# Rotary attention between two expert-routing layers, with normalisation, over eight batches

A Trainium2 kernel in raw Bass, and a series of changes to it. Each change is traced through the code, then its result is given.

Each engine runs its own instruction stream, written by functions such as `scalar_program` and `vector_program`, and counting semaphores alone order the streams. Batches of 1024 tokens are first normalised, routed and scattered into `buf_d[0]`, and `experts(0)` runs eight experts over blocks of `CAP` rows. Attention then runs in `NS` steps: TensorE makes scores and weighted values, ScalarE takes exponentials into `PB`, and each half of a unit gathers in PSUM bank `V_BANK` until it is copied to `YU` and counted in `pv_out`. Side generators interleave projection, second routing and settling with these steps, and `experts(1)` closes the kernel. Matrix operands are split into a rounded part and a remainder, for example `BHR` and `BLR`, so that products keep close to float32 accuracy.

## The inputs

The reference program's inputs, by name, type and shape:

~~~text
L0_attn_x: float32 [8, 1024, 256]
L0_attn_wq: float32 [256, 256]
L0_attn_wk: float32 [256, 256]
L0_attn_wv: float32 [256, 256]
L0_attn_wproj: float32 [256, 256]
L0_attn_g_rms: float32 [16]
L0_ffn_w_switch: float32 [256, 8]
L0_ffn_b_switch: float32 [8]
L0_ffn_w1: float32 [8, 256, 1024]
L0_ffn_b1: float32 [8, 1024]
L0_ffn_w2: float32 [8, 1024, 256]
L0_ffn_b2: float32 [8, 256]
~~~

## The kernel

This version passes the check below. Parts that the changes do not touch are left out, as marked.

~~~python
import numpy as np
import concourse.bass as bass
from concourse import mybir
from collections import namedtuple
from contextlib import ExitStack
F32 = mybir.dt.float32
F32R = mybir.dt.float32r
BF16 = mybir.dt.bfloat16
I32 = mybir.dt.int32
ALU = mybir.AluOpType
ACT = mybir.ActivationFunctionType
AX = mybir.AxisListType
D = 256
H = 16
HD = 16
SEQ = 1024
NE = 8
HID = 1024
EPS = 1e-5
PIECE_Q = (0, 0, 1)
PIECE_K = (0, 1, 0)
ROWS_S, ROWS_ST = 49, 51
ROW, SENT = 516, 260
XC, SCC, TKC, MUC, RSC = 256, 512, 513, 514, 515
RELU_DVE = (3, 6)
UNIT = 16
BATCH = 64
LAG = 20
LATE = 2
HEADS, HEADS_ALONE = (1, 3, 0, 2), (0, 1, 2, 3)
RECIP = 21
EARLY = 12
XT_AT = (9, 10, 11, 12)
QK_AT = (16, 18, 20, 22, 24, 26, 28, 30)
ROOT_AT = (24, 32)
VALUES_AT = (52, 54, 56, 57)
PIECES = ((29, 0, 0), (31, 0, 1), (37, 0, 2), (39, 0, 3), (41, 1, 0), (43, 1, 1), (45, 1, 2), (47, 1, 3))
PIECES_0 = ((40, 0, 0), (41, 0, 2), (42, 1, 0), (43, 1, 2), (0, 1, 1), (1, 1, 3), (2, 0, 1), (4, 0, 3))
BEGIN = {1: 4, 2: 55, **{b: BATCH * (b - 1) - EARLY for b in range(3, 8)}}
PROJ_AT = (32, 33, 34, 35, 36, 37, 38, 39)
Way = namedtuple("Way", "stats mean inverse bias normal transposes turned logits logits_out back shift exp softmax "
                        "onehot count counted slots own settle scatter")
FIRST = (
# ... lines 44 to 76 left out
FIRST_END = 242
LEAVE = 43
LATER = Way(stats=[LEAVE - 8 + i for i in range(8)], mean=LEAVE, inverse=LEAVE, bias=LEAVE,
            normal=[LEAVE + 1 + i for i in range(4)], transposes=[LEAVE + t for t in (3, 4, 6, 8)],
            turned=[LEAVE + t for t in (3, 4, 6, 8)], logits=LEAVE + 10, logits_out=LEAVE + 10, back=LEAVE + 11,
            shift=LEAVE + 12, exp=LEAVE + 13, softmax=LEAVE + 14, onehot=LEAVE + 16, count=LEAVE + 19,
            counted=LEAVE + 19, slots=LEAVE + 20, own=LEAVE + 18,
            settle=[LEAVE + 23 + i for i in range(4)], scatter=[LEAVE + 27 + i for i in range(8)])
LAST = LEAVE + 35
AGAIN = (1, 48, 30, 2, 22, 6, 9)
AGAIN_AT = {17: 7, 18: 7, 19: 7, 20: 5}
RING = (4, 5, 6)
V_BANK = 7
RING_ALONE = (4, 5, 6, 1, 2, 3)
PRE, POST = 6, 7
class Own:
    def __init__(self, sem):
        self.sem, self.n = sem, 0
    def out(self, inst):
        inst.then_inc(self.sem, 1)
        self.n += 1
    def wait(self, e):
        e.wait_ge(self.sem, self.n)
class Side:
    def __init__(self):
        self.live = []
    def begin(self, base, gen):
        at = next(gen, None)
        if at is not None:
            self.live.append([base, base + at, gen])
    def run(self, n):
        for s in self.live:
            while s[1] is not None and s[1] <= n:
                at = next(s[2], None)
                s[1] = None if at is None else s[0] + at
        self.live = [s for s in self.live if s[1] is not None]
def way_of(c, NB):
    return LATER if c >= NB else FIRST[c]
def values_at(b, g):
    return VALUES_AT[g] - (4 if b == 2 else 0) if b else BATCH - 5 + g
def pieces(b, first=0, count=8):
    table = PIECES if b else PIECES_0
    for k in range(first, first + count):
        at, hf, j = table[k]
        yield k, at, hf, j, sum(p[1] == hf for p in table[:k])
def prepare(side, n, b, pre_x, split, values=None):
    side.begin(n, pre_x(b))
    side.begin(n, split(b) if b else split(b, 0, 4))
    if values is not None:
        for g in range(4):
            side.begin(n, values(b, g))
def build_program(nc, NB, x_in, wqkv, wproj, gq, wsw, bsw, w1, b1, w2, b2, cst, out):
    T = NB * SEQ
    NT = T // 128
    CAP = T // (2 * NE)
    CT = CAP // 128
    SLOTS = NE * CAP
    NU = NB * 4
    NS = NU * UNIT
    buf_d = [nc.dram_tensor(f"buf{i}", (SLOTS, SENT), F32, kind="Internal").ap() for i in range(2)]
    x2_d = nc.dram_tensor("x2d", (T, D), F32, kind="Internal").ap()
    after_d = [x2_d, out]
    rs_d = [nc.dram_tensor(f"rs{i}", (4, SEQ), F32, kind="Internal").ap() for i in range(2)]
    qs_d = [nc.dram_tensor(f"qs{i}", (2, 2 * D, SEQ), F32, kind="Internal").ap() for i in range(2)]
    ctx = ExitStack()
    with ctx:
        def sb(name, shape, dt=F32):
            return ctx.enter_context(nc.sbuf_tensor(name, shape, dt))
        def sem(name):
            return ctx.enter_context(nc.semaphore(name))
        def sems(name, n):
            return [sem(f"{name}{i}") for i in range(n)]
        QX = sb("QX", [128, 8, ROW])
        XTH = sb("XTH", [128, 2, SEQ], F32R)
# ... lines 151 to 153 left out
        XTP = nc.alloc_sbuf_tensor_at("XTP", [128, 2, SEQ], F32, offset=xt_at)
        XTL = nc.alloc_sbuf_tensor_at("XTL", [128, 2, SEQ], F32R, offset=xt_at)
        LT = sb("LT", [128, 256])
        CST = sb("CST", [128, 256 + NT + 64 + 64 + 128])
        CC = CST[:, 0:128].rearrange("p (t d) -> p t d", t=8)
        SS_ = CST[:, 128:256].rearrange("p (t d) -> p t d", t=8)
        TOK = CST[:, 256:256 + NT]
        o = 256 + NT
        DESC = CST[:, o:o + 64].rearrange("p (t e) -> p t e", e=8)
        ECAP = CST[:, o + 64:o + 128].rearrange("p (t e) -> p t e", e=8)
        IDN = CST[:, o + 128:o + 256]
        TRI = sb("TRI", [128, 128], BF16)
        ONES = sb("ONES", [128, 128], BF16)
        NEGH = sb("NEGH", [128, 32])
        GQ = sb("GQ", [128, 2, 16])
        TA = sb("TA", [128, 8, 2, 16])
        TB = sb("TB", [128, 8, 2, 16])
        WQH = sb("WQH", [128, 2, 768], F32R)
# ... lines 172 to 174 left out
        WQKV = nc.alloc_sbuf_tensor_at("WQKV", [128, 2, 768], F32, offset=wq_at)
        WQL = nc.alloc_sbuf_tensor_at("WQL", [128, 2, 768], F32R, offset=wq_at)
        WP = sb("WP", [128, 2, D])
        WSW = sb("WSW", [128, 2, 32])
        BSW = sb("BSW", [128, NE])
        B1 = sb("B1", [128, NE, 8])
        ST6 = sb("ST6", [128, 3, 8, 6])
        MV = sb("MV", [128, 3, 8, 2])
        VE = sb("VE", [128, 3, 8])
        SM = [sb(f"SM{i}", [128, 11, 64]) for i in range(2)]
        OHB = sb("OHB", [128, 3, 8, 8], BF16)
        CB = sb("CB", [128, 8], BF16)
        CF = sb("CF", [128, 2, 8])
        IDX = sb("IDX", [128, 2, NT], I32)
        NMX = sb("NMX", [128, 2, 32])
        MT = sb("MT", [32, 2, 2, 128], F32R)
        MR = sb("MR", [32, 2, 128])
        RS = sb("RS", [128, 3, 8])
        NB_ = sb("NB", [128, 3, 8])
        AB = sb("AB", [128, 2, 2, 8])
        RQ = sb("RQ", [128, 2, 128])
        RY = sb("RY", [128, 2, 128])
        RT = sb("RT", [128, 2, 128])
        RC = sb("RC", [128, 2, 32])
# ... lines 199 to 203 left out
        def put(name, shape, dt=F32, here=None):
            off = at[0] if here is None else here
            n = int(np.prod(shape[1:])) * (2 if dt == BF16 else 4) // 4
            if here is None:
                at[0] += n
            assert off + n <= words, (name, off, n)
            return nc.alloc_sbuf_tensor_at(name, shape, dt, offset=arena_at + 4 * off)
        def put2(name, shape):
            here = at[0]
            return put(name, shape), put(name + "R", shape, F32R, here=here)
        QK = put("QK", [128, 3, 512])
        T3 = put("T3", [128, 512])
        SQ = put("SQ", [128, 512])
        qr_at = at[0]
        QR = put("QR", [128, 8, 512])
        PX = put("PX", [128, 8, 256], here=qr_at + 2048)
        HI = put("HI", [128, 2, 512], F32R)
        R1, LO = put2("R1", [128, 2, 512])
        V17 = [put(f"V17{i}", [128, 8, H, 17]) for i in range(2)]
        QF = [put(f"QF{i}", [128, 2048], F32R) for i in range(3)]
        KF = [put(f"KF{i}", [128, 2048], F32R) for i in range(3)]
        PB = [put(f"PB{i}", [128, 2048]) for i in range(3)]
        YU = put("YU", [128, 2, 512])
        YT = put("YT", [128, 2, 1024])
        SB = put("SB", [128, 1024])
# ... lines 229 to 233 left out
        ZW = 4 * SENT
        ZT = put("ZT", [128, ZW])
        TRIF = put("TRIF", [128, 128])
        ONESF = put("ONESF", [128, 128])
        nx_at = at[0]
        HL, HLR = put2("HL", [128, 8, CAP])
        HHR = put("HHR", [128, 8, CAP], F32R)
        BL, BLR = put2("BL", [128, 2, CAP])
        BHR = put("BHR", [128, 2, CAP], F32R)
        BUF = [put(f"BUF{i}", [128, CT, SENT]) for i in range(3)]
        XB = put("XB", [128, CT, D])
        YO = [put(f"YO{i}", [128, CT, D]) for i in range(2)]
        B2 = put("B2", [128, NE, D])
        SIX = put("SIX", [128, NE, CT], I32)
        at[0] = nx_at
        xbuf = [QX] + [put(f"NX{i}", [128, 8, ROW]) for i in range(4)]
        SM += [put("SM2", [128, 11, 64])]
        XTP2 = put("XTP2", [128, 2, SEQ])
        PS = ctx.enter_context(nc.psum_tensor("PS", [128, 8, 512], F32))
        ld_cst, ld_par, ld_gq, ld_big, ld_b2 = sem("ld_cst"), sem("ld_par"), sem("ld_gq"), sem("ld_big"), sem("ld_b2")
        ld_tri = sem("ld_tri")
        ld_x, ld_px, ld_qx = sems("ld_x", NB), sem("ld_px"), sem("ld_qx")
        ld_w, ld_buf = sems("ld_w", 2), sems("ld_buf", 3)
        zeroed = sems("zeroed", 2)
        scat, st_x, st_o, st_y = sems("scat", 8), sems("st_x", NB), sems("st_o", 4), sems("st_y", 2)
        st_q, ld_u, ld_m = sems("st_q", 2), sems("ld_u", 3), sems("ld_m", 3)
        set_z, set_up, set_act = sem("set_z"), sem("set_up"), sem("set_act")
        ln_dev, ln_x0 = sem("ln_dev"), sem("ln_x0")
        ln_ve, ln_rs, ln_xn = sem("ln_ve"), sem("ln_rs"), sem("ln_xn")
# ... lines 263 to 286 left out
        def xtq_bank(c, g):
            return g if c < NB else place["xtq", 4 * c + g]
        def lg_bank(c):
            return 4 + c % 2 if c < NB else place["lg", c]
        def lt_bank(c):
            return 7 if c < NB else place["lt", c]
        def cum_bank(c):
            return 6 if c < NB else place["cum", c]
        def xtq(c, g):
            return (XTP2 if c < NB and c % 2 else XTP)[:, :, g * 256:(g + 1) * 256]
        def heads(j):
            return HEADS if j < NS - LAG else HEADS_ALONE
        def batch_x(c):
            return xbuf[c % 5] if c < NB else QX
        def h_evicted(X, c8):
            n = sum(i in RELU_DVE for i in range(c8 + 1))
            if c8 in RELU_DVE:
                return h_dve, len(RELU_DVE) * X + n
            return h_act, (8 - len(RELU_DVE)) * X + c8 + 1 - n
        def rows(dram, b):
            return dram[b * SEQ:(b + 1) * SEQ, :].rearrange("(t p) d -> p t d", p=128)
        zw = SLOTS * SENT // 128 // ZW
        def sync_program(e):
            def zero(i, z):
                e.dma_start(buf_d[i].rearrange("(p z r) d -> z p (r d)", p=128, z=zw)[z], ZT[:, :]).then_inc(zeroed[i], 16)
            def load_w(X):
                k, x = X % 2, X % NE
                if X >= 2:
                    e.wait_ge(l2_full, 4 * (X - 1))
                e.dma_start(W1[k][:, :, :], w1[x].rearrange("(c p) n -> p c n", p=128)).then_inc(ld_w[k], 16)
                e.dma_start(W2[k][:, :, :], w2[x].rearrange("(k p) n -> p k n", p=128)).then_inc(ld_w[k], 16)
            def load_buf(X):
                ph, x = divmod(X, NE)
                if x >= 3:
                    e.wait_ge(yo_done, 4 * (X - 2))
                e.dma_start(BUF[x % 3][:, :, :],
                            buf_d[ph][x * CAP:(x + 1) * CAP, :].rearrange("(c p) d -> p c d", p=128)
                            ).then_inc(ld_buf[x % 3], 16)
            def experts(ph):
                for i in range(8):
                    e.wait_ge(scat[i], 16 * NB * (ph + 1))
                if ph:
                    e.wait_ge(pv_out, 2 * NU)
                    e.wait_ge(pj_full, 8 * NB)
                for x in range(3):
                    load_buf(NE * ph + x)
                e.dma_start(B2[:, :, :], b2.partition_broadcast(128)).then_inc(ld_b2, 16)
                for x in range(NE):
                    X = NE * ph + x
                    if x + 2 < NE:
                        load_w(X + 2)
# ... lines 338 to 342 left out
            def store_x(c):
                e.wait_ge(settled, 8 * c + 8)
                e.dma_start(rows(after_d[c // NB], c % NB), batch_x(c)[:, :, 0:D]).then_inc(st_x[c] if c < NB else st_o[c % 4], 16)
            def load_px(b):
                if b:
                    e.wait_ge(sp_full, 8 * b if b > 1 else 6)
                e.dma_start(PX[:, :, :], rows(x2_d, b)).then_inc(ld_px, 16)
            def stores(b, first=0, count=8):
                for k, at, hf, j, m in pieces(b, first, count):
# ... lines 352 to 356 left out
                    for pc, src in enumerate((HI, LO)):
                        e.dma_start(qs_d[b % 2][pc, j * 128:(j + 1) * 128, hf * 512:(hf + 1) * 512],
                                    src[:, k % 2, :].bitcast(F32)).then_inc(st_q[k % 2], 16)
            def load_unit(u):
                b, hq = divmod(u, 4)
# ... lines 362 to 376 left out
            def load_max(u):
                e.wait_ge(mt_out, u + 1)
                for pc in range(2):
                    for ab in range(2):
                        row = 64 * ab + ROWS_S + pc
                        e.dma_start(QF[u % 3][row:row + 1, :].bitcast(F32).rearrange("q (a n) -> q a n", n=128),
                                    MT[16 * ab:16 * ab + 16, u % 2, pc, :].bitcast(F32)).then_inc(ld_m[u % 3], 16)
            def gather(u):
                b, hq = divmod(u, 4)
                q, half = divmod(u, 2)
                e.wait_ge(pv_out, 2 * u + 2)
                if hq == 0 and b:
                    e.wait_ge(pj_full, 8 * b)
                if u >= 2:
                    e.wait_ge(st_rc[u % 2], 16 * (u // 2))
                for h in range(4):
                    e.dma_start(RC[32 * h:32 * h + 32, u % 2, :],
                                YU[32 * h + 16:32 * h + 17, :, :].rearrange("q t (i x) -> q (t i) x", x=32)
                                ).then_inc(ld_rc, 16)
                for h in range(4):
                    row = 64 * half + 16 * h
                    e.dma_start(YT[row:row + 16, hq // 2, :].rearrange("p (t n) -> p t n", t=2),
                                YU[32 * h:32 * h + 16, :, :]).then_inc(ld_y, 16)
            def spread(u):
                q, half = divmod(u, 2)
# ... lines 402 to 410 left out
            def load_qx(b):
                if b:
                    e.wait_ge(st_o[(b - 1) % 4], 16 * ((b - 1) // 4 + 1))
                    for i in range(8):
                        e.wait_ge(scat[i], 16 * (NB + b))
                e.dma_start(QX[:, :, XC:XC + D], rows(x2_d, b)).then_inc(ld_qx, 16)
# ... lines 417 to 435 left out
            def after(b):
                yield 16
                load_qx(b)
                yield LEAVE + 28
                store_x(NB + b)
            def load_x(c):
                e.dma_start(batch_x(c)[:, :, XC:XC + D], rows(x_in, c)).then_inc(ld_x[c], 16)
# ... lines 443 to 510 left out
        def tensor_program(e):
            busy = {}
            def take(bank):
                if bank in busy:
                    e.wait_ge(*busy[bank])
            def transposes(bank, blocks):
                for j, block in enumerate(blocks):
                    m = e.transpose(PS[:, bank, j * 128:(j + 1) * 128], block, IDN)
                return m
            ringed, banks = [0], list(RING)
            def ring(kind, i):
                bank = place[kind, i] = banks[ringed[0] % len(banks)]
                ringed[0] += 1
                return bank
# ... lines 525 to 574 left out
            def experts(ph):
                def gathered(X):
                    for g in range(0, CT, 2):
                        bank = PRE + g // 2
                        e.wait_ge(xb_done, 4 * X + g + 2)
                        take(bank)
                        transposes(bank, [XB[:, g + i, c * 128:(c + 1) * 128] for c in range(2) for i in range(2)]
                                   ).then_inc(bt_full, 1)
                        busy[bank] = (bt_out, 2 * X + g // 2 + 1)
                for bank in range(8):
                    take(bank)
                for i in range(8):
                    e.wait_ge(scat[i], 16 * NB * (ph + 1))
                again(AGAIN[4])
                gathered(NE * ph)
                again(AGAIN[5])
                for x in range(NE):
                    X = NE * ph + x
                    k = x % 2
                    e.wait_ge(w1_lo, 4 * X + 4)
                    e.wait_ge(bt_lo, 2 * X + 2)
                    for c8 in range(8):
                        bank = c8 % 2
# ... lines 598 to 639 left out
            def projected(y, t, lo, hi):
                for c in range(2):
                    for x, w in ((XTL, WQH), (XTH, WQL), (XTH, WQH)):
                        m = e.matmul(y, x[:, c, t * 128:(t + 1) * 128], w[:, c, lo:hi],
                                     start=(c == 0 and x is XTL), stop=(c == 1 and x is XTH and w is WQH))
                return m
            def split(b, first=0, count=8):
                for k, at, hf, j, m in pieces(b, first, count):
                    yield at
                    e.wait_ge(rope_out[hf], 4 * b + 4)
                    bank = ring("split", 8 * b + k)
                    take(bank)
                    transposes(bank, [QR[:, 4 * hf + i, j * 128:(j + 1) * 128] for i in range(4)]).then_inc(sp_full, 1)
                    busy[bank] = (sp_raw, 8 * b + k + 1)
# ... lines 654 to 673 left out
            def maxima(u):
                yield 16
                e.wait_ge(s_max, 32 * u + 32)
                bank = ring("mt", u)
                take(bank)
                e.transpose(PS[0:32, bank, 0:128], NMX[:, u % 2, :], IDN).then_inc(mt_full, 1)
                busy[bank] = (mt_hi, u + 1)
# ... lines 681 to 720 left out
            def again(times, bank=0):
                for i in range(times):
                    e.matmul(PS[:, bank, :], ONES[:, :], ONES[:, :].unsqueeze(1).to_broadcast([128, 4, 128]),
                             start=True, stop=True)
# ... lines 725 to 792 left out
            e.wait_ge(e_out, 64 * NU)
            e.wait_ge(pv_out, 2 * NU)
            experts(1)
        def scalar_program(e):
            def normalized(xx, dev, k, rs, n, xn, when, count=8):
                src, dst = xx
                for i in range(count):
                    yield when[i // 2]
                    if i == 0:
                        e.wait_ge(rs, n + 1)
                    e.activation(dst(i), src(i), ACT.Identity, scale=dev(i), bias=NB_[:, k, i:i + 1]
                                 ).then_inc(xn, 1)
            def routed_x(c):
                xx, k, k3 = batch_x(c), c % 2 if c < NB else 1, c % 3 if c < NB else 1
                way = way_of(c, NB)
                src, dst = lambda i: xx[:, i, XC:XC + D], lambda i: xx[:, i, 0:D]
                dev = (lambda i: xx[:, i, RSC:RSC + 1]) if c < NB else lambda i: RS[:, k3, i:i + 1]
                if c < NB or c == 2 * NB - 1:
                    yield from normalized((src, dst), dev, k3, ln_rs, c, ln_xn, way.normal, 8 if c else 4)
                for i in range(8):
                    yield way.settle[i // 2]
                    if i == 0:
                        e.wait_ge(rt_ab, c + 1)
                    e.activation(dst(i), src(i), ACT.Identity, scale=AB[:, k, 0, i:i + 1], bias=AB[:, k, 1, i:i + 1]
                                 ).then_inc(settled, 1)
            def turned(c):
                way = way_of(c, NB)
                for g in range(4):
                    yield way.turned[g]
                    e.wait_ge(xtq_full, 4 * c + g + 1)
                    if 2 <= c < NB and g == 0:
                        e.wait_ge(lg_full, c - 1)
                    e.copy(xtq(c, g), PS[:, xtq_bank(c, g), :].rearrange("p (a n) -> p a n", a=2)).then_inc(xtq_out, 1)
            def route(c):
                way = way_of(c, NB)
# ... lines 828 to 830 left out
                if c:
                    e.wait_ge(lt_full, c)
                e.copy(LT[:, :], PS[:, lg_bank(c), 0:256]).then_inc(lg_out, 1)
                yield way.exp
                e.wait_ge(rt_sub, c + 1)
                e.activation(SM[k][:, 2, :], SM[k][:, 1, :], ACT.Exp).then_inc(rt_exp, 1)
                yield way.counted
                e.wait_ge(cum_full, c + 1)
                e.copy(SM[k][:, 5, :], PS[:, cum_bank(c), 0:64]).then_inc(cum_out, 1)
            def split_w1(X):
                k = X % 2
                e.wait_ge(ld_w[k], 32 * (X // 2 + 1))
                if X:
                    e.wait_ge(l1_full, 8 * X)
                for n in range(4):
                    c, h = divmod(n, 2)
                    e.copy(W1H[:, c, h * 512:h * 512 + 512], W1[k][:, c, h * 512:h * 512 + 512]).then_inc(w1_hi, 1)
            def split_w2(X):
                k = X % 2
                e.wait_ge(ld_w[k], 32 * (X // 2 + 1))
                if X >= 2:
                    e.wait_ge(l2_full, 4 * (X - 1))
                for n in range(4):
                    e.copy(W2H[k][:, 2 * n:2 * n + 2, :], W2[k][:, 2 * n:2 * n + 2, :]).then_inc(w2_hi, 1)
            def experts(ph):
                def gathered(X):
                    if X:
                        e.wait_ge(l1_full, 8 * X)
                    for g in range(0, CT, 2):
                        cols = slice(g * 128, (g + 2) * 128)
                        e.wait_ge(bt_full, 2 * X + g // 2 + 1)
                        e.copy(BL[:, :, cols], PS[:, PRE + g // 2, :].rearrange("p (a n) -> p a n", a=2)
                               ).then_inc(bt_out, 1)
                        e.wait_ge(bt_out, 2 * X + g // 2 + 1)
                        e.copy(BHR[:, :, cols], BL[:, :, cols]).then_inc(bt_hi, 1)
                gathered(NE * ph)
                for x in range(NE):
                    X = NE * ph + x
                    if X:
                        e.wait_ge(l2_full, 4 * X)
                    for c8 in range(8):
                        e.wait_ge(l1_full, 8 * X + c8 + 1)
# ... lines 873 to 875 left out
                        e.wait_ge(*h_evicted(X, c8))
                        e.copy(HHR[:, c8, :], HL[:, c8, :]).then_inc(h_hi, 1)
                    if x + 1 < NE:
                        gathered(X + 1)
                        split_w1(X + 1)
                        split_w2(X + 1)
            def pre_x(b):
                if b == 0:
                    yield from normalized([lambda i: PX[:, i, :]] * 2, lambda i: RS[:, 0, i:i + 1], 0, pn_rs, b, pn_xn, [6 + i for i in range(4)])
                for g in range(4):
# ... lines 886 to 888 left out
                    e.copy(XTH[:, :, g * 256:(g + 1) * 256], src)
                    e.copy(XTP[:, :, g * 256:(g + 1) * 256], src).then_inc(xt_raw, 1)
                for t in range(8):
                    yield QK_AT[t]
# ... lines 893 to 895 left out
                    if n >= 3:
                        e.wait_ge(rope_free, n - 2)
                    e.copy(QK[:, n % 3, :], PS[:, bank, :]).then_inc(qk_out, 1)
                    if n:
                        e.wait_ge(sq_sum, n)
                    e.activation(SQ[:, :], PS[:, bank, :], ACT.Square).then_inc(qk_sq, 1)
            def split(b, first=0, count=8):
                for k, at, hf, j, m in pieces(b, first, count):
                    n = 8 * b + k
                    yield at
                    e.wait_ge(sp_full, n + 1)
                    if n >= 2:
                        e.wait_ge(st_q[n % 2], 32 * (n // 2))
                    e.copy(HI[:, n % 2, :], PS[:, place["split", n], :])
                    e.copy(R1[:, n % 2, :], PS[:, place["split", n], :]).then_inc(sp_raw, 1)
            def values(b, g):
                yield values_at(b, g)
                e.wait_ge(v_full, 4 * b + g + 1)
                if g == 0:
                    e.wait_ge(set_up, 2)
                    if b >= 2:
                        e.wait_ge(pv_full, 64 * (b - 1))
                e.copy(V17[b % 2][:, 2 * g:2 * g + 2, :, 0:16],
                       PS[:, place["v", 4 * b + g], :].rearrange("p (t h d) -> p t h d", t=2, h=H)).then_inc(v_out, 1)
            def post(b):
                for t in range(8):
                    yield PROJ_AT[t]
                    e.wait_ge(pj_full, 8 * b + t + 1)
                    if t == 0 and b:
                        e.wait_ge(st_o[(b - 1) % 4], 16 * ((b - 1) // 4 + 1))
                    e.copy(QX[:, t, 0:D], PS[:, place["pj", 8 * b + t], 0:256]).then_inc(pj_out, 1)
            def maxima(u):
                yield 16
                e.wait_ge(mt_full, u + 1)
                if u >= 2:
                    e.wait_ge(ld_m[(u - 2) % 3], 64 * ((u - 2) // 3 + 1))
                e.copy(MT[:, u % 2, 0, :], PS[0:32, place["mt", u], 0:128])
                e.copy(MR[:, u % 2, :], PS[0:32, place["mt", u], 0:128]).then_inc(mt_hi, 1)
            def exponential(j, i):
                h, tile = heads(j)[i], 4 * j + i
                e.wait_ge(e_full, tile + 1)
                if j >= 3 and i == 0:
                    e.wait_ge(pv_full, j - 2)
                e.activation(PB[j % 3][:, h * 512:(h + 1) * 512], PS[:, place["e", tile], :], ACT.Exp
                             ).then_inc(e_out, 1)
            def weighed(j):
                u, r = divmod(j, UNIT)
                th, sbk = divmod(r, 8)
                if sbk == 7:
                    e.wait_ge(pv_full, j + 1)
                    if u:
                        e.wait_ge(ld_y, 64 * u)
                        e.wait_ge(ld_rc, 64 * u)
                    e.copy(YU[:, th, :], PS[:, V_BANK, :]).then_inc(pv_out, 1)
            e.wait_ge(set_z, 1)
            e.activation(LT[:, 0:1], ZT[:, 0:1], ACT.Exp)
# ... lines 952 to 963 left out
            e.wait_ge(ld_big, 48)
            e.copy(WQH[:, :, :], WQKV[:, :, :]).then_inc(wq_hi, 1)
            for k in range(NB):
                e.wait_ge(st_x[k], 16)
# ... lines 968 to 975 left out
            def ones():
                for k in range(3):
                    for t in (QF[k], KF[k]):
                        e.copy(t[32:64, :], ONES[32:64, 0:1].to_broadcast([32, 2048]))
                        e.copy(t[96:128, :], ONES[96:128, 0:1].to_broadcast([32, 2048])).then_inc(set_act, 1)
                    yield BATCH - 1
            side.begin(0, ones())
# ... lines 983 to 985 left out
            for n in range(NS + LAST):
# ... lines 987 to 999 left out
                    side.begin(n, maxima(n // UNIT))
                j = n - LAG
                on = 0 <= j < NS
                if on:
                    for i in range(3):
                        exponential(j, i)
                if 0 <= j - LATE < NS:
                    weighed(j - LATE)
                if on:
                    exponential(j, 3)
                side.run(n)
                if n == NS + LAG + LATE:
                    e.wait_ge(pv_full, 16 * NU)
                    split_w1(NE)
                    split_w2(NE)
# ... lines 1015 to 1019 left out
        def vector_program(e):
            own = own_v
            def moments(k, src, at_stats, at_mean, here, ve, mean=None):
                for i in range(8):
                    yield at_stats[i]
# ... lines 1025 to 1033 left out
                if mean is not None:
                    e.tensor_copy(mean, MV[:, k, :, 0])
                e.tensor_scalar(VE[:, k, :], MV[:, k, :, 1], EPS, None, ALU.add).then_inc(ve, 1)
            def route(c):
                ph, b = divmod(c, NB)
                k = c % (3 if c < NB else 2)
                xx, way = batch_x(c), way_of(c, NB)
                def here(i):
                    if c < NB:
                        if i == 0:
                            e.wait_ge(ld_x[c], 16)
                            if c >= 3:
                                e.wait_ge(ln_dev, c - 2)
                    elif i % 2 == 0:
                        e.wait_ge(res_out, 4 * b + i // 2 + 1)
                src = lambda i: xx[:, i, XC:XC + D]
                yield from moments(c % 3 if c < NB else 1, src, way.stats, way.mean, here, ln_ve, xx[:, :, MUC])
                if c < NB:
# ... lines 1052 to 1056 left out
                    if c == 0:
                        for i in range(4, 8):
                            e.tensor_scalar(xx[:, i, 0:D], src(i), MV[:, k3, i, 0:1], xx[:, i, RSC:RSC + 1],
                                            ALU.subtract, ALU.mult).then_inc(ln_x0, 1)
                v = lambda j: SM[k][:, j, :].rearrange("p (t e) -> p t e", e=8)
                s8 = lambda j: SM[k][:, 9, j * 8:j * 8 + 8]
# ... lines 1063 to 1067 left out
                e.tensor_tensor(
                    v(0).rearrange("p (g j) e -> p j g e", j=2),
                    PS[:, lt_bank(c), 0:256].rearrange("p (j g x) -> p j g x", j=2, g=4)[:, :, :, 0:NE],
                    BSW[:, :].unsqueeze(1).unsqueeze(1).to_broadcast([128, 2, 4, 8]), ALU.add).then_inc(lt_out, 1)
                e.wait_ge(lt_out, c + 1)
                own.out(e.tensor_reduce(s8(0), v(0), AX.X, ALU.max))
                own.wait(e)
                e.tensor_tensor(v(1), v(0), bc(s8(0)), ALU.subtract).then_inc(rt_sub, 1)
                yield way.softmax
                e.wait_ge(rt_exp, c + 1)
# ... lines 1078 to 1087 left out
                own.wait(e)
                e.scalar_tensor_tensor(xx[:, :, SCC], s8(3), 0.5, s8(4), ALU.mult, ALU.mult).then_inc(rt_sc, 1)
                e.tensor_scalar(xx[:, :, TKC], TOK[:, b * 8:b * 8 + 8], -1.0, float(SLOTS + T), ALU.mult, ALU.add)
                yield way.onehot
# ... lines 1092 to 1128 left out
                own.out(e.tensor_tensor(t8(2), t8(1), t8(0), ALU.mult))
                yield later(way.slots, 3)
                own.wait(e)
                own.out(e.tensor_tensor(t8(3), t8(2), s8(7), ALU.add))
                own.wait(e)
                e.tensor_copy(IDX[:, ph, b * 8:b * 8 + 8], t8(3)).then_inc(rt_idx, 1)
                if c < NB:
                    yield way.own
                    if c >= 2:
                        e.wait_ge(settled, 8 * (c - 1))
                    e.wait_ge(rt_sc, c + 1)
                    e.wait_ge(ln_rs, c + 1)
                    own.out(e.tensor_tensor(AB[:, c % 2, 0, :], xx[:, :, SCC], xx[:, :, RSC], ALU.mult))
                    own.out(e.tensor_tensor(AB[:, c % 2, 1, :], xx[:, :, SCC], NB_[:, k3, :], ALU.mult))
                    own.wait(e)
                    e.tensor_scalar(AB[:, c % 2, 0, :], AB[:, c % 2, 0, :], 1.0, None, ALU.add).then_inc(rt_ab, 1)
            def split_w1(X):
                k = X % 2
                for n in range(4):
                    c, h = divmod(n, 2)
                    part = slice(h * 512, h * 512 + 512)
                    e.wait_ge(w1_hi, 4 * X + n + 1)
                    e.tensor_tensor(W1L[k][:, c, part], W1[k][:, c, part], W1H[:, c, part].bitcast(F32), ALU.subtract
                                    ).then_inc(w1_lo, 1)
            def split_w2(X):
                k = X % 2
                for n in range(4):
                    part = slice(2 * n, 2 * n + 2)
                    e.wait_ge(w2_hi, 4 * X + n + 1)
                    e.tensor_tensor(W2L[k][:, part, :], W2[k][:, part, :], W2H[k][:, part, :].bitcast(F32),
                                    ALU.subtract).then_inc(w2_lo, 1)
            def experts(ph):
                def gathered(X):
                    for g in range(0, CT, 2):
                        cols = slice(g * 128, (g + 2) * 128)
                        e.wait_ge(bt_hi, 2 * X + g // 2 + 1)
                        e.tensor_tensor(BLR[:, :, cols], BL[:, :, cols], BHR[:, :, cols].bitcast(F32), ALU.subtract
                                        ).then_inc(bt_lo, 1)
                e.wait_ge(ld_buf[0], 16 * (3 * ph + 1))
                for g in range(CT):
                    e.tensor_scalar(XB[:, g, :], BUF[0][:, g, 0:D], BUF[0][:, g, MUC - XC:MUC - XC + 1],
                                    BUF[0][:, g, RSC - XC:RSC - XC + 1], ALU.subtract, ALU.mult).then_inc(xb_done, 1)
                gathered(NE * ph)
                for x in range(NE):
                    X = NE * ph + x
                    k, q = x % 2, x % 3
                    for c8 in range(8):
                        if c8 in RELU_DVE:
                            e.wait_ge(l1_full, 8 * X + c8 + 1)
                            e.tensor_scalar(HL[:, c8, :], PS[:, c8 % 2, 0:CAP], B1[:, x, c8:c8 + 1], 0.0,
                                            ALU.add, ALU.max).then_inc(h_dve, 1)
                        e.wait_ge(h_hi, 8 * X + c8 + 1)
                        e.tensor_tensor(HLR[:, c8, :], HL[:, c8, :], HHR[:, c8, :].bitcast(F32), ALU.subtract
                                        ).then_inc(h_lo, 1)
                    if x + 1 < NE:
                        gathered(X + 1)
                        split_w1(X + 1)
                        split_w2(X + 1)
                    e.wait_ge(ld_buf[q], 16 * ((3, 3, 2)[q] * ph + x // 3 + 1))
                    own.out(e.tensor_scalar(SIX[:, x, :], BUF[q][:, :, TKC - XC], -1.0, float(T), ALU.mult, ALU.add))
                    if x == 0:
                        e.wait_ge(ld_b2, 16 * (ph + 1))
                    if X >= 2:
                        e.wait_ge(st_y[k], 64 * (X // 2))
                    for s in range(CT):
                        e.wait_ge(l2_full, 4 * X + s + 1)
                        e.tensor_tensor(YO[k][:, s, :], PS[:, 2 + s, 0:D], B2[:, x, :], ALU.add).then_inc(yo_sum, 1)
                    for s in range(CT):
                        e.wait_ge(yo_sum, 4 * X + s + 1)
                        e.scalar_tensor_tensor(YO[k][:, s, :], YO[k][:, s, :], BUF[q][:, s, SCC - XC:SCC - XC + 1],
                                               BUF[q][:, s, 0:D], ALU.mult, ALU.add).then_inc(yo_done, 1)
            def pre_x(b):
                def here(i):
                    if i == 0:
                        e.wait_ge(ld_px, 16 * (b + 1))
                yield from moments(0, lambda i: PX[:, i, :], [i // 2 for i in range(8)], 4, here, pn_ve)
                for t in range(8):
# ... lines 1206 to 1211 left out
                    e.tensor_reduce(RQ[:, hf, 32 * kk:32 * kk + 32], SQ[:, :].rearrange("p (g d) -> p g d", d=16),
                                    AX.X, ALU.add).then_inc(sq_sum, 1)
                    if b == 0:
                        turn(e, own, n, t)
# ... lines 1216 to 1222 left out
            def split(b, first=0, count=8):
                for k, at, hf, j, m in pieces(b, first, count):
                    if k < 4 and b == 0:
                        yield at + 1
                        e.wait_ge(sp_raw, 8 * b + k + 1)
                        e.tensor_tensor(LO[:, k % 2, :], R1[:, k % 2, :], HI[:, k % 2, :].bitcast(F32), ALU.subtract
                                        ).then_inc(sp_lo[hf], 1)
            def maxima(u):
                p = u % 2
                yield UNIT + 1
                e.wait_ge(mt_hi, u + 1)
                e.tensor_tensor(MT[:, p, 1, :], MR[:, p, :], MT[:, p, 0, :].bitcast(F32), ALU.subtract
                                ).then_inc(mt_out, 1)
            def sums(u):
                yield LAG + LATE + RECIP
                e.wait_ge(ld_rc, 64 * (u + 1))
                e.reciprocal(RC[:, u % 2, :], RC[:, u % 2, :]).then_inc(y_rec, 1)
            def maximum(n, i):
                u, r = divmod(n, UNIT)
                tile = 2 * n + i
                e.wait_ge(s_full, tile + 1)
                at = 16 * i + r
                e.tensor_reduce(NMX[:, u % 2, at:at + 1], PS[:, 2 * i:2 * i + 2, :], AX.XY, ALU.max, negate=True
                                ).then_inc(s_max, 1)
# ... lines 1247 to 1279 left out
            own.out(e.memset(V17[1][:, :, :, 16:17], 1.0))
            e.memset(PS[:, V_BANK, :], 0.0).then_inc(set_up, 1)
            prepare(side, 0, 0, pre_x, split)
            for n in range(BATCH):
                side.run(n)
            for n in range(NS + LAST):
# ... lines 1286 to 1296 left out
                    side.begin(n, sums(n // UNIT))
                if n < NS:
                    maximum(n, 0)
                side.run(n)
                if n < NS:
                    maximum(n, 1)
                if n == NS + LAG + LATE:
                    split_w1(NE)
                    split_w2(NE)
            for k in range(4):
                e.wait_ge(st_o[k], 16 * NB // 4)
            for i in range(8):
                e.wait_ge(scat[i], 32 * NB)
# ... lines 1310 to 1328 left out
        def scale(e, n):
            t = n % 8
            hf, kk = divmod(t, 4)
            e.tensor_tensor(g32(QR[:, t, :]), g32(QR[:, t, :]),
                            RY[:, hf, 32 * kk:32 * kk + 32].unsqueeze(2).to_broadcast([128, 32, 16]), ALU.mult
                            ).then_inc(rope_out[hf], 1)
        def gpsimd_program(e):
# ... lines 1336 to 1358 left out
                        in_=xx[:, i, XC:ROW], in_offset=None, bounds_check=SLOTS - 1, oob_is_err=False
                        ).then_inc(scat[i], 16)
            def experts(ph):
                def normalized(X):
                    x = X % NE
                    q = x % 3
                    e.wait_ge(ld_buf[q], 16 * ((3, 3, 2)[q] * ph + x // 3 + 1))
                    e.wait_ge(bt_full, 2 * X)
                    for g in range(CT):
                        e.tensor_scalar(XB[:, g, :], BUF[q][:, g, 0:D], BUF[q][:, g, MUC - XC:MUC - XC + 1],
                                        BUF[q][:, g, RSC - XC:RSC - XC + 1], ALU.subtract, ALU.mult).then_inc(xb_done, 1)
                normalized(NE * ph + 1)
                for k in range(4 if ph else NB):
                    e.wait_ge(*((st_o[k], 16 * NB // 4) if ph else (st_x[k], 16)))
                for x in range(NE):
                    X = NE * ph + x
# ... lines 1375 to 1383 left out
            def root(m):
# ... lines 1385 to 1401 left out
                m_.then_inc(rq_root, 1)
            def normalized(src, dst, k, xn):
                for i in range(8):
                    e.tensor_scalar(dst(i), src(i), RS[:, k, i:i + 1], NB_[:, k, i:i + 1], ALU.mult, ALU.add
                                    ).then_inc(xn, 1)
# ... lines 1407 to 1434 left out
            def split(b, first=0, count=8):
                for k, at, hf, j, m in pieces(b, first, count):
                    if b or k >= 4:
                        yield at + 1
                        e.wait_ge(sp_raw, 8 * b + k + 1)
                        e.tensor_tensor(LO[:, k % 2, :], R1[:, k % 2, :], HI[:, k % 2, :].bitcast(F32), ALU.subtract
                                        ).then_inc(sp_lo[hf], 1)
            def post(b):
                for g in range(4):
                    yield PROJ_AT[2 * g + 1] + 1
                    e.wait_ge(pj_out, 8 * b + 2 * g + 2)
                    e.wait_ge(ld_qx, 16 * (b + 1))
                    e.tensor_tensor(QX[:, 2 * g:2 * g + 2, XC:XC + D], QX[:, 2 * g:2 * g + 2, 0:D],
                                    QX[:, 2 * g:2 * g + 2, XC:XC + D], ALU.add).then_inc(res_out, 1)
# ... lines 1449 to 1511 left out
def shape_constants(NB):
    T = NB * SEQ
    NT = T // 128
    inv = (1.0 / np.float32(10000.0) ** (np.arange(0, HD, 2, dtype=np.float32) / np.float32(HD))).astype(np.float32)
    fr = np.outer(np.arange(SEQ, dtype=np.float32), inv).astype(np.float32)
    def bf16(a):
        w = np.ascontiguousarray(a.astype(np.float32)).view(np.uint32)
        w = (w + 0x7FFF + ((w >> 16) & 1)) & np.uint32(0xFFFF0000)
        return w.view(np.float32)
# ... lines 1521 to 1526 left out
    desc = np.tile(8 - e, (128, 8))
    ecap = np.tile(e * cap, (128, 8))
# ... lines 1529 to 1547 left out
def kernel(**inputs):
# ... lines 1549 to 1554 left out
    aps = [nc.dram_tensor(k, v.shape, F32, kind="ExternalInput").ap() for k, v in arrays.items()]
    out = nc.dram_tensor("out_x", (shape[0] * SEQ, D), F32, kind="ExternalOutput").ap()
# ... lines 1557 to 1560 left out
~~~

## The check

Each version is built for the chip and then run in the instruction-level simulator with its race detector on. The run must end, and the outputs must be finite and agree with the reference within bounds. A version can fail by a data race (a PSUM bank conflict among them), a semaphore race, a deadlock, NaN or inf, wrong values, a read of memory that it has not written, or a refusal by the build. The simulator fills memory that was never written with NaN and refuses most reads of bytes that still belong to an earlier tile.

## Change 1, to the kernel above

This one passes the check and is taken as given; a later change starts from it.

~~~diff
--- before.py
+++ after.py
@@ -1237,6 +1237,14 @@
                 yield LAG + LATE + RECIP
                 e.wait_ge(ld_rc, 64 * (u + 1))
                 e.reciprocal(RC[:, u % 2, :], RC[:, u % 2, :]).then_inc(y_rec, 1)
+            def weighed(j):
+                u, r = divmod(j, UNIT)
+                th, sbk = divmod(r, 8)
+                if sbk == 7:
+                    e.wait_ge(pv_full, j + 1)
+                    e.wait_ge(ld_y, 64 * u)
+                    e.wait_ge(ld_rc, 64 * u)
+                    e.tensor_copy(YU[:, th, :], PS[:, V_BANK, :]).then_inc(pv_out, 1)
             def maximum(n, i):
                 u, r = divmod(n, UNIT)
                 tile = 2 * n + i
~~~

## Change 2, to the kernel above

This one passes the check and is taken as given; a later change starts from it.

~~~diff
--- before.py
+++ after.py
@@ -253,7 +253,7 @@
         ld_cst, ld_par, ld_gq, ld_big, ld_b2 = sem("ld_cst"), sem("ld_par"), sem("ld_gq"), sem("ld_big"), sem("ld_b2")
         ld_tri = sem("ld_tri")
         ld_x, ld_px, ld_qx = sems("ld_x", NB), sem("ld_px"), sem("ld_qx")
-        ld_w, ld_buf = sems("ld_w", 2), sems("ld_buf", 3)
+        ld_w, ld_buf, ld_first = sems("ld_w", 2), sems("ld_buf", 3), sems("ld_first", CT)
         zeroed = sems("zeroed", 2)
         scat, st_x, st_o, st_y = sems("scat", 8), sems("st_x", NB), sems("st_o", 4), sems("st_y", 2)
         st_q, ld_u, ld_m = sems("st_q", 2), sems("ld_u", 3), sems("ld_m", 3)
~~~

## Change 3, on top of change 1

~~~diff
--- before.py
+++ after.py
@@ -809,7 +809,7 @@
                 dev = (lambda i: xx[:, i, RSC:RSC + 1]) if c < NB else lambda i: RS[:, k3, i:i + 1]
                 if c < NB or c == 2 * NB - 1:
                     yield from normalized((src, dst), dev, k3, ln_rs, c, ln_xn, way.normal, 8 if c else 4)
-                for i in range(8):
+                for i in range(8 if c != 2 * NB - 2 else 0):
                     yield way.settle[i // 2]
                     if i == 0:
                         e.wait_ge(rt_ab, c + 1)
@@ -1003,7 +1003,7 @@
                 if on:
                     for i in range(3):
                         exponential(j, i)
-                if 0 <= j - LATE < NS:
+                if n < NS and 0 <= j - LATE:
                     weighed(j - LATE)
                 if on:
                     exponential(j, 3)
@@ -1132,6 +1132,13 @@
                 own.out(e.tensor_tensor(t8(3), t8(2), s8(7), ALU.add))
                 own.wait(e)
                 e.tensor_copy(IDX[:, ph, b * 8:b * 8 + 8], t8(3)).then_inc(rt_idx, 1)
+                if c == 2 * NB - 2:
+                    for i in range(8):
+                        yield way.settle[i // 2]
+                        if i == 0:
+                            e.wait_ge(rt_ab, c + 1)
+                        e.tensor_scalar(xx[:, i, 0:D], src(i), AB[:, 1, 0, i:i + 1], AB[:, 1, 1, i:i + 1],
+                                        ALU.mult, ALU.add).then_inc(settled, 1)
                 if c < NB:
                     yield way.own
                     if c >= 2:
@@ -1308,6 +1315,8 @@
                 side.run(n)
                 if n < NS:
                     maximum(n, 1)
+                elif n - LAG - LATE < NS:
+                    weighed(n - LAG - LATE)
                 if n == NS + LAG + LATE:
                     split_w1(NE)
                     split_w2(NE)
~~~

The change moves to VectorE the settling of batch `2 * NB - 2` and the `YU` copies that fall at `n >= NS`. Two things are to be checked: whether all eight `settled` increments of that batch precede any from batch `2 * NB - 1`, and whether the two engines' `weighed` calls together copy each half once, in the order that waits on `pv_out` assume.

`NB` is 8, so VectorE settles batch 14 and ScalarE still settles batch 15. `store_x(14)` waits for `settled` at 120: 112 from batches 0 to 13 and eight from VectorE. Batch 15 enters `QX` by `load_qx(7)`, which waits for `st_o[2]` at 32, the completion of `store_x(14)`. Its `res_out` needs that load, its statistics need `res_out`, and `routed_x(15)` opens on `ln_rs` at 16. So 120 is reached before batch 15 adds. `load_qx(6)` holds batch 14 behind `store_x(13)` likewise. The moved loop keeps its `rt_ab` wait, and nothing of `route(14)` follows it. Batch 14 takes its attention output from units 24 to 27, whose copies, up to step 447, stay on ScalarE.

ScalarE's test passes steps 0 to 489 and VectorE's `elif` steps 490 to 511. The copies number 61 and 3, together `2 * NU`. VectorE's first waits for `pv_full` at 496. Step 495's product takes `PB[0]`, which ScalarE fills at `n = 515`, after its last `V_BANK` copy at `n = 509`; the Trainium skill's PSUM page calls that queue strict FIFO. `sums(u)` comes no sooner than `16u + 43`, after the copy at `16u + 37`, so `sums` never stands ahead of the copy that it needs.

Verdict: it passes the check.

Result: the version passed the check.

## Change 4, on top of change 2

~~~diff
--- before.py
+++ after.py
@@ -83,7 +83,7 @@
             counted=LEAVE + 19, slots=LEAVE + 20, own=LEAVE + 18,
             settle=[LEAVE + 23 + i for i in range(4)], scatter=[LEAVE + 27 + i for i in range(8)])
 LAST = LEAVE + 35
-AGAIN = (1, 48, 30, 2, 22, 6, 9)
+AGAIN = (1, 48, 30, 2, 14, 3, 9)
 AGAIN_AT = {17: 7, 18: 7, 19: 7, 20: 5}
 RING = (4, 5, 6)
 V_BANK = 7
@@ -303,6 +303,10 @@
             if c8 in RELU_DVE:
                 return h_dve, len(RELU_DVE) * X + n
             return h_act, (8 - len(RELU_DVE)) * X + c8 + 1 - n
+        def buf_in(x, ph):
+            return 16 * ((2, 3, 2)[x % 3] * ph + x // 3 + (1 if x % 3 else 0))
+        def copied(X, g):
+            return 2 * X + g // 2 - 1 - 2 * (X // NE)
         def rows(dram, b):
             return dram[b * SEQ:(b + 1) * SEQ, :].rearrange("(t p) d -> p t d", p=128)
         zw = SLOTS * SENT // 128 // ZW
@@ -328,7 +332,11 @@
                 if ph:
                     e.wait_ge(pv_out, 2 * NU)
                     e.wait_ge(pj_full, 8 * NB)
-                for x in range(3):
+                for g in range(CT):
+                    e.dma_start(BUF[0][:, g, :], buf_d[ph][g * 128:(g + 1) * 128, :]).then_inc(ld_first[g], 16)
+                for g in range(CT):
+                    e.wait_ge(ld_first[g], 16 * (ph + 1))
+                for x in range(1, 3):
                     load_buf(NE * ph + x)
                 e.dma_start(B2[:, :, :], b2.partition_broadcast(128)).then_inc(ld_b2, 16)
                 for x in range(NE):
@@ -580,7 +588,7 @@
                         take(bank)
                         transposes(bank, [XB[:, g + i, c * 128:(c + 1) * 128] for c in range(2) for i in range(2)]
                                    ).then_inc(bt_full, 1)
-                        busy[bank] = (bt_out, 2 * X + g // 2 + 1)
+                        busy[bank] = (bt_out, copied(X, g)) if X % NE else (bt_lo, 2 * X + g // 2 + 1)
                 for bank in range(8):
                     take(bank)
                 for i in range(8):
@@ -1164,11 +1172,15 @@
                         e.wait_ge(bt_hi, 2 * X + g // 2 + 1)
                         e.tensor_tensor(BLR[:, :, cols], BL[:, :, cols], BHR[:, :, cols].bitcast(F32), ALU.subtract
                                         ).then_inc(bt_lo, 1)
-                e.wait_ge(ld_buf[0], 16 * (3 * ph + 1))
                 for g in range(CT):
+                    e.wait_ge(ld_first[g], 16 * (ph + 1))
                     e.tensor_scalar(XB[:, g, :], BUF[0][:, g, 0:D], BUF[0][:, g, MUC - XC:MUC - XC + 1],
                                     BUF[0][:, g, RSC - XC:RSC - XC + 1], ALU.subtract, ALU.mult).then_inc(xb_done, 1)
-                gathered(NE * ph)
+                for g in range(0, CT, 2):
+                    cols = slice(g * 128, (g + 2) * 128)
+                    e.wait_ge(bt_hi, 2 * NE * ph + g // 2 + 1)
+                    e.tensor_tensor(BLR[:, :, cols], PS[:, PRE + g // 2, :].rearrange("p (a n) -> p a n", a=2),
+                                    BHR[:, :, cols].bitcast(F32), ALU.subtract).then_inc(bt_lo, 1)
                 for x in range(NE):
                     X = NE * ph + x
                     k, q = x % 2, x % 3
@@ -1184,7 +1196,8 @@
                         gathered(X + 1)
                         split_w1(X + 1)
                         split_w2(X + 1)
-                    e.wait_ge(ld_buf[q], 16 * ((3, 3, 2)[q] * ph + x // 3 + 1))
+                    if x:
+                        e.wait_ge(ld_buf[q], buf_in(x, ph))
                     own.out(e.tensor_scalar(SIX[:, x, :], BUF[q][:, :, TKC - XC], -1.0, float(T), ALU.mult, ALU.add))
                     if x == 0:
                         e.wait_ge(ld_b2, 16 * (ph + 1))
@@ -1362,7 +1375,7 @@
                 def normalized(X):
                     x = X % NE
                     q = x % 3
-                    e.wait_ge(ld_buf[q], 16 * ((3, 3, 2)[q] * ph + x // 3 + 1))
+                    e.wait_ge(ld_buf[q], buf_in(x, ph))
                     e.wait_ge(bt_full, 2 * X)
                     for g in range(CT):
                         e.tensor_scalar(XB[:, g, :], BUF[q][:, g, 0:D], BUF[q][:, g, MUC - XC:MUC - XC + 1],
~~~

The change loads each phase's first `BUF[0]` in `CT` pieces on `ld_first`, subtracts `BHR` directly from `PS` for that expert, and alters the `ld_buf` and `bt_out` thresholds and `AGAIN`. Two things are to be checked: whether every `PRE` bank is fully read before `gathered` refills it under `copied`, and whether `buf_in` equals the `ld_buf` increments issued by each expert's load.

`CT` is 4, so each expert fills banks 6 and 7 once. Each TensorE iteration opens with waits that include `e.wait_ge(bt_lo, 2 * X + 2)`, and `gathered(NE * ph)` is the one `gathered` call before the loop, so the refill for `X + 1` comes after that wait. `bt_lo` follows `bt_hi`, and ScalarE issues the `BHR` copy only after its `BL` copy out of `PS` has counted in `bt_out`. Both banks are thus read, although `copied` is 2 or 4 below ScalarE's count. For a phase's first expert VectorE reads `PS` itself; its `bt_hi` wait puts that after ScalarE's read of the bank and of `BL`, whose bytes `BLR` shares, and `busy` uses `bt_lo`.

Expert 0 arrives by four DMAs, each adding 16 per phase to its `ld_first[g]`, as `16 * (ph + 1)` asks. `ld_buf[0]` then counts experts 3 and 6, `ld_buf[1]` experts 1, 4 and 7, `ld_buf[2]` experts 2 and 5: `(2, 3, 2)` per phase. `buf_in(3, ph)` is `16 * (2 * ph + 1)` and `buf_in(7, ph)` is `16 * (3 * ph + 3)`, exactly those loads. `again(AGAIN[4])` and `again(AGAIN[5])`, which the new values shorten, repeat matmuls into bank 0.

Verdict: it passes the check.

Result: the version passed the check.

## Change 5, on top of change 4

~~~diff
--- before.py
+++ after.py
@@ -83,7 +83,7 @@
             counted=LEAVE + 19, slots=LEAVE + 20, own=LEAVE + 18,
             settle=[LEAVE + 23 + i for i in range(4)], scatter=[LEAVE + 27 + i for i in range(8)])
 LAST = LEAVE + 35
-AGAIN = (1, 48, 30, 2, 14, 3, 9)
+AGAIN = (1, 48, 30, 2, 22, 6, 9)
 AGAIN_AT = {17: 7, 18: 7, 19: 7, 20: 5}
 RING = (4, 5, 6)
 V_BANK = 7
@@ -869,9 +869,12 @@
                         e.wait_ge(bt_full, 2 * X + g // 2 + 1)
                         e.copy(BL[:, :, cols], PS[:, PRE + g // 2, :].rearrange("p (a n) -> p a n", a=2)
                                ).then_inc(bt_out, 1)
-                        e.wait_ge(bt_out, 2 * X + g // 2 + 1)
+                        e.wait_ge(bt_out, copied(X, g))
                         e.copy(BHR[:, :, cols], BL[:, :, cols]).then_inc(bt_hi, 1)
-                gathered(NE * ph)
+                for g in range(0, CT, 2):
+                    e.wait_ge(bt_full, 2 * NE * ph + g // 2 + 1)
+                    e.copy(BHR[:, :, g * 128:(g + 2) * 128], PS[:, PRE + g // 2, :].rearrange("p (a n) -> p a n", a=2)
+                           ).then_inc(bt_hi, 1)
                 for x in range(NE):
                     X = NE * ph + x
                     if X:
~~~

The change makes ScalarE write each phase's first `BHR` straight from `PS`, without `BL` or `bt_out`, waits on `copied` for other experts, and raises two `AGAIN` counts. Two things are to be checked: whether `copied` equals the `bt_out` count after each remaining `BL` copy in both phases, and whether earlier readers of `BHR` have finished before the first expert's write without the `l1_full` wait.

`bt_out` is now incremented only in `gathered`, for seven experts a phase with two copies each. After the `BL` copy of expert `X` in phase 0 the count is `2 * (X - 1) + g // 2 + 1`, which is `copied` there: 1 and 2 for expert 1, 13 and 14 for expert 7. Expert 9 makes 15 and 16, and `copied(9, 0)` is 18 - 1 - 2 = 15; expert 15 ends at 28. Every wait asks for its own copy and no more. In a first expert, VectorE reads `PS` only after `bt_hi`, so the two engines never read one bank together.

`BHR` is read by VectorE's subtract and by the first-layer matmuls. At expert 0, `if X` already skipped the `l1_full` wait, and the write still stands behind `bt_full`. At expert 8 the dropped wait was for 64. ScalarE passed that same value in phase 0, at `e.wait_ge(l1_full, 8 * X + c8 + 1)` with `X` = 7 and `c8` = 7. Those matmuls had waited for `bt_lo` at 16, so the subtract is done too. The larger `AGAIN` counts only repeat matmuls into bank 0.

Verdict: it passes the check.

Result: the version passed the check.

## Change 6, on top of change 4

~~~diff
--- before.py
+++ after.py
@@ -869,9 +869,12 @@
                         e.wait_ge(bt_full, 2 * X + g // 2 + 1)
                         e.copy(BL[:, :, cols], PS[:, PRE + g // 2, :].rearrange("p (a n) -> p a n", a=2)
                                ).then_inc(bt_out, 1)
-                        e.wait_ge(bt_out, 2 * X + g // 2 + 1)
+                        e.wait_ge(bt_out, copied(X, g))
                         e.copy(BHR[:, :, cols], BL[:, :, cols]).then_inc(bt_hi, 1)
-                gathered(NE * ph)
+                for g in range(0, CT, 2):
+                    e.wait_ge(bt_full, 2 * NE * ph + g // 2 + 1)
+                    e.copy(BHR[:, :, g * 128:(g + 2) * 128], PS[:, PRE + g // 2, :].rearrange("p (a n) -> p a n", a=2)
+                           ).then_inc(bt_hi, 1)
                 for x in range(NE):
                     X = NE * ph + x
                     if X:
~~~

The change makes ScalarE write each phase's first `BHR` straight from `PS`, skipping `BL` and `bt_out`, and makes `gathered` wait on `copied` for the other experts. Two things are to be checked: whether each `bt_out` wait through `copied` covers the `BL` copy it guards in both phases, and whether the first expert's `BHR` write follows every earlier use of its bytes without the `l1_full` wait.

A phase's first expert now increments `bt_hi` twice and `bt_out` not at all, so a phase adds 14 to `bt_out`. In phase 0 the two copies of expert `X` bring it to `2 * X - 1` and `2 * X`, and `copied(X, g)` gives those values for `g` 0 and 2. In phase 1 the term `2 * (X // NE)` takes off the second skipped pair: expert 9 waits for 15 and 16, just past 14. The `BHR` copy therefore never reads `BL` before it is written, and no threshold lies above the count. `bt_hi` still gains two per expert, as VectorE's waits assume.

The first expert's write waits for `bt_full` at `2 * NE * ph + g // 2 + 1`. Expert 0 never had an `l1_full` wait. For expert 8 that is 17 and 18, transposes which TensorE issues after phase 0's matmuls, the last readers of `BHR`. The Trainium skill's TensorE page says matmuls complete in program order. Expert 7's matmuls waited for `bt_lo` at 16, so VectorE's reads are over too. VectorE then reads the bank after `bt_hi`, and the refill waits for `bt_lo`.

Verdict: it passes the check.

Result: the version passed the check.
